# A change to a kernel

A Trainium2 kernel in raw Bass. Each change is traced through the code before it is run; then its result is given, and at the end why.

## The inputs

From the reference program:

~~~python
kernel_name = 'mk_xattn_ffn_d1_seqx_r4_925c16'
~~~

The reference program's inputs, by name, type and shape:

~~~text
x: float32 [32, 128, 1024]
ctx_1024: float32 [32, 128, 256]
L0_xattn_Wq: float32 [128, 128]
L0_xattn_Wk: float32 [128, 128]
L0_xattn_Wv: float32 [128, 128]
L0_xattn_Wskip: float32 [128, 128]
L0_ffn_qweight: int32 [512, 1024]
L0_ffn_scales: float32 [1024, 1]
L0_ffn_zeros: float32 [1024, 1]
L0_ffn_bias: float32 [1024]
~~~

## The kernel

This version passes the check below. Parts that the changes do not touch are left out, as marked.

~~~python
import numpy as np
import concourse.bass as bass
from concourse import mybir
from contextlib import ExitStack
F32 = mybir.dt.float32
F32R = mybir.dt.float32r
F16 = mybir.dt.float16
BF16 = mybir.dt.bfloat16
I32 = mybir.dt.int32
ALU = mybir.AluOpType
ACT = mybir.ActivationFunctionType
AX = mybir.AxisListType
def xattn_ffn_program(nc, x, ctx_in, wq, wk, wv, wskip, qweight, scales, zeros, bias, out):
    B, C, N = x.shape
    M = ctx_in.shape[2]
    OUT = qweight.shape[1]
    P = nc.NUM_PARTITIONS
    HALF = 512
    HALVES = N // HALF
    NT = N // P
    MT = M // P
    CHUNKS = 4
    TPC = NT // CHUNKS
    KT = N // P
    QT = qweight.shape[0] // P
    ZT = OUT // P
    EPS = 1e-5
    XN_SCALE = 1024.0
    P_SCALE = 2.0 ** 14
    V_TOP = 2.0 ** 15
    TINY = 1e-10
    SM_SCALE = 1.0 / float(np.sqrt(np.float32(C)))
    ZERO, SCALE, RECIP, QUOT, SPLIT, PRODS, REM, TMP, WORK, TERMS = 0, 1, 2, 3, 4, 8, 12, 13, 14, 16
    PARTS, ROWS = 3, 16
    ROUND = float(2 ** 23)
    es = ExitStack()
    with es:
        def sb(name, shape, dt=F32):
            return es.enter_context(nc.sbuf_tensor("sb_" + name, shape, dt))
        def pb(name, shape, dt=F32):
            return es.enter_context(nc.psum_tensor("ps_" + name, shape, dt))
        def sem(name):
            return es.enter_context(nc.semaphore("s_" + name))
        def sems(name, n):
            return [sem(f"{name}{k}") for k in range(n)]
        wq_sb, wk_sb, wv_sb, wskip_sb = (sb(n, [C, C]) for n in ("wq", "wk", "wv", "wskip"))
        KEY, VAL, SKIP = range(3)
# ... lines 48 to 84 left out
        st1, st2 = (sb(n, [P, HALVES, 6]) for n in ("st1", "st2"))
        mv1, mv2 = (sb(n, [P, 2]) for n in ("mv1", "mv2"))
        rstd1 = sb("rstd1", [P, 2])
        ve1, ve2, rstd2, nb2, rs2 = (sb(n, [P, 1]) for n in ("ve1", "ve2", "rstd2", "nb2", "rs2"))
        ps_e = [pb(f"e{k}", [P, TPC, M]) for k in range(2)]
        ps_o = [pb(f"o{k}", [P, HALF]) for k in range(HALVES)]
        ps_kv = pb("kv", [P, 2 * M])
# ... lines 92 to 104 left out
        xc_done, xchi_done, xclo_done = (sem(n) for n in ("xc", "xchi", "xclo"))
        amax_done, kv_done, t_step, kvhi_done, kvlo_done = (sem(n) for n in ("amax", "kv", "t_step", "kvhi", "kvlo"))
        scores_done, max_done, exp_done = sems("scores", CHUNKS), sems("max", CHUNKS), sems("exp", CHUNKS)
        rsum_done, norm_done = sems("rsum", CHUNKS), sems("norm", CHUNKS)
        phi_done, plo_done, pt_loaded = sems("phi", HALVES), sems("plo", HALVES), sems("pt_loaded", HALVES)
        attn_done, x1_done = sems("attn", HALVES), sems("x1", HALVES)
        st2_done, mv2_done, ve2_done, rstd2_done = (sem(n) for n in ("st2", "mv2", "ve2", "rstd2"))
        nb2_done, xn_done, xnhi_done, xnlo_done = (sem(n) for n in ("nb2", "xn", "xnhi", "xnlo"))
        last_lo_done, last_hi_loaded = sem("last_lo"), sem("last_hi_loaded")
        rs_step, rs_done = sem("rs_step"), sem("rs")
        xnt_loaded = sems("xnt_loaded", 2)
        y_done, prod_done, out_done = sems("y", HALVES), sems("prod", HALVES), sems("out", HALVES)
        def ran(b, back=0):
            return 0 <= b - back < B
        def nth(k, slots, per=16):
            return (k // slots + 1) * per
        def run_steps(step, first):
            for t in range(first, B + 3):
                step(t)
# ... lines 124 to 126 left out
            def load_x(k):
                sp.dma_start(x_sb[:, k % 4, :], x[k, :, :]).then_inc(x_loaded[k % 4], 16)
            def load_ctx(k):
                sp.dma_start(ctx_sb[:, k % 2, :], ctx_in[k, :, :]).then_inc(ctx_loaded[k % 2], 16)
# ... lines 131 to 142 left out
            def turn_probs(b, h):
                sp.wait_ge(phi_done[h], b + 1)
                if ran(b, 1):
                    sp.wait_ge(attn_done[h], b)
                sp.dma_start_transpose(pt_hi[:, h, :, :].rearrange("m k (t n) -> m (k t) n", n=P),
                                       p_hi[:, h, :, :].rearrange("n k m -> n (k m)")).then_inc(pt_loaded[h], 16)
                sp.wait_ge(plo_done[h], b + 1)
                sp.dma_start_transpose(pt_lo[:, h, :, :].rearrange("m k (t n) -> m (k t) n", n=P),
                                       p_lo[:, h, :, :].rearrange("n k m -> n (k m)")).then_inc(pt_loaded[h], 16)
# ... lines 152 to 165 left out
            def step(t):
                b, a, c = t, t - 1, t - 3
                if ran(c):
                    for h in range(HALVES):
                        cols = slice(h * HALF, (h + 1) * HALF)
                        sp.wait_ge(out_done[h], c + 1)
                        sp.dma_start(out[c, :, cols], o_sb[:, c % 2, cols]).then_inc(stored[c % 2], 16)
                if ran(t + 3):
                    sp.wait_ge(kv_done, t + 2)
                    load_ctx(t + 3)
                    sp.wait_ge(x1_done[1], a + 1)
                    load_x(t + 3)
                if ran(b):
                    turn_probs(b, 0)
                    turn_probs(b, 1)
                if ran(a):
                    turn_xn(a)
# ... lines 183 to 202 left out
        def _(pool):
# ... lines 204 to 216 left out
            def write_out(c, h):
                pool.wait_ge(prod_done[h], c + 1)
                if ran(c, 2) and h == 0:
                    pool.wait_ge(stored[c % 2], nth(c - 2, 2, 32))
                cols = slice(h * HALF, (h + 1) * HALF)
                pool.tensor_tensor(o_sb[:, c % 2, cols], prod[:, h, :], x1[:, c % 3, cols],
                                   ALU.add).then_inc(out_done[h], 1)
            def normalise(b, j):
                pool.wait_ge(rsum_done[j], b + 1)
                for t in range(TPC):
                    last = pool.tensor_scalar(prob[:, j, t, :], prob[:, j, t, :], rsum[:, j, t:t + 1], P_SCALE,
                                              ALU.mult, ALU.mult)
                last.then_inc(norm_done[j], 1)
            def inverse_std1(m):
                pool.wait_ge(ve1_done, m + 1)
                if ran(m, 2):
                    pool.wait_ge(kvlo_done, m - 1)
                pool.tensor_tensor(rstd1[:, m % 2:m % 2 + 1], ve1[:, :], neg_half[:, :],
                                   ALU.pow).then_inc(rstd1_done, 1)
            def centred_lo(n, h):
                if h == 0:
                    pool.wait_ge(xchi_done, n)
                cols = slice(h * HALF, (h + 1) * HALF)
                pool.tensor_tensor(xc_lo[:, n % 3, cols], xc[:, cols], xc_hi[:, n % 3, cols].bitcast(F32),
                                   ALU.subtract).then_inc(xclo_done, 1)
            def inverse_std2(a):
                pool.wait_ge(ve2_done, a + 1)
                if ran(a, 1):
                    pool.wait_ge(xn_done, a)
                pool.tensor_tensor(rstd2[:, :], ve2[:, :], neg_half[:, :], ALU.pow).then_inc(rstd2_done, 1)
                pool.wait_ge(rstd2_done, a + 1)
                pool.tensor_scalar(nb2[:, :], mv2[:, 0:1], rstd2[:, :], -1.0, ALU.mult,
                                   ALU.mult).then_inc(nb2_done, 1)
            def split_row_sum(a):
                part = xn_lo[:, KT, :].bitcast(BF16)
                pool.wait_ge(xn_done, a + 1)
                if a == 0:
                    pool.wait_ge(seed_made, 4)
                else:
                    pool.wait_ge(xnt_loaded[(a - 1) % 2], nth(a - 1, 2, 32))
                pool.tensor_copy(part[:, 0:3], rs2[:, 0:1].broadcast_to((P, 3))).then_inc(rs_step, 1)
                pool.wait_ge(rs_step, 3 * a + 1)
                pool.tensor_tensor(rs_rest[:, :], rs2[:, :], part[:, 0:1], ALU.subtract).then_inc(rs_step, 1)
                pool.wait_ge(rs_step, 3 * a + 2)
                pool.tensor_copy(part[:, 3:5], rs_rest[:, 0:1].broadcast_to((P, 2))).then_inc(rs_step, 1)
                pool.wait_ge(rs_step, 3 * a + 3)
                pool.tensor_tensor(part[:, 5:6], rs_rest[:, :], part[:, 3:4], ALU.subtract).then_inc(rs_done, 1)
            def xn_low(a):
                pool.wait_ge(xnhi_done, a + 1)
                for k in (0, KT // 2) if a < B - 1 else (0,):
                    last = pool.tensor_tensor(xn_lo[:, k:k + KT // 2, :], xn[:, k:k + KT // 2, :],
                                              xn_hi[:, k:k + KT // 2, :], ALU.subtract)
                last.then_inc(xnlo_done, 1)
            zp_count = [0]
            def link(ins):
                zp_count[0] += 1
                ins.then_inc(zp_step, 1)
                pool.wait_ge(zp_step, zp_count[0])
            def zp(k, n=1):
                return zp_sb[:, k:k + n, :]
            def split(hi, lo, v, tmp):
                link(pool.tensor_scalar(tmp, v, 4097.0, None, ALU.mult))
                link(pool.tensor_tensor(hi, tmp, v, ALU.subtract))
                link(pool.tensor_tensor(hi, tmp, hi, ALU.subtract))
                link(pool.tensor_tensor(lo, v, hi, ALU.subtract))
            def zero_point_quotient():
                pool.wait_ge(zs_loaded, 48)
                split(zp(SPLIT + 2), zp(SPLIT + 3), zp(SCALE), zp(TMP))
                pool.wait_ge(recip_done, 1)
                link(pool.tensor_tensor(zp(QUOT), zp(ZERO), zp(RECIP), ALU.mult))
                split(zp(SPLIT), zp(SPLIT + 1), zp(QUOT), zp(TMP))
            def zero_point_remainder():
                link(pool.tensor_tensor(zp(PRODS, 4).rearrange("p (u v) t -> p u v t", v=2),
                                        zp(SPLIT, 2).unsqueeze(2).broadcast_to((P, 2, 2, ZT)),
                                        zp(SPLIT + 2, 2).unsqueeze(1).broadcast_to((P, 2, 2, ZT)), ALU.mult))
                for k in range(4):
                    link(pool.tensor_tensor(zp(REM), zp(REM if k else ZERO), zp(PRODS + k), ALU.subtract))
                link(pool.tensor_tensor(zp(TMP), zp(REM), zp(RECIP), ALU.mult))
                link(pool.tensor_tensor(zp(QUOT), zp(QUOT), zp(TMP), ALU.add))
            def zero_point_rounding():
                size, sign, small = zp(WORK), zp(WORK + 1), zp(TMP)
                link(pool.tensor_scalar(sign, zp(QUOT), 0.0, 2.0, ALU.is_ge, ALU.mult))
                link(pool.tensor_scalar(sign, sign, 1.0, None, ALU.subtract))
                link(pool.tensor_tensor(size, zp(QUOT), sign, ALU.mult))
                link(pool.tensor_scalar(small, size, ROUND, None, ALU.is_lt))
                link(pool.tensor_scalar(size, size, ROUND, None, ALU.add))
                link(pool.tensor_scalar(size, size, ROUND, None, ALU.subtract))
                link(pool.tensor_tensor(size, size, sign, ALU.mult))
                link(pool.tensor_tensor(size, size, zp(QUOT), ALU.subtract))
                link(pool.tensor_tensor(size, size, small, ALU.mult))
                link(pool.tensor_tensor(zp(QUOT), zp(QUOT), size, ALU.add))
            def seed_sources():
                link(pool.tensor_scalar(zp(TERMS), zp(QUOT), -1.0 / XN_SCALE, None, ALU.mult))
                link(pool.tensor_tensor(zp(TERMS + 1), bias_sb[:, :].unsqueeze(1), zp(RECIP), ALU.mult))
                part = [term_parts[:, k, :, :] for k in range(PARTS)]
                link(pool.tensor_copy(part[0], zp(TERMS, 2)))
                link(pool.tensor_tensor(zp(WORK, 2), zp(TERMS, 2), part[0], ALU.subtract))
                link(pool.tensor_copy(part[1], zp(WORK, 2)))
                link(pool.tensor_tensor(part[2], zp(WORK, 2), part[1], ALU.subtract))
                for first, n, term in ((0, 3, 0), (3, 2, 0), (5, 1, 0), (6, 3, 1)):
                    pool.tensor_copy(seed_src[:, :, first:first + n],
                                     term_parts[:, 0:n, term, :].rearrange("p k t -> p t k")).then_inc(src_done, 1)
            def run_in():
                inverse_std1(0)
                zero_point_quotient()
                inverse_std1(1)
                normalise(0, 0)
                normalise(0, 1)
                centred_lo(1, 0)
                normalise(0, 2)
                centred_lo(1, 1)
                normalise(0, 3)
                zero_point_remainder()
                inverse_std1(2)
                normalise(1, 0)
                centred_lo(2, 0)
                normalise(1, 1)
                centred_lo(2, 1)
                zero_point_rounding()
                inverse_std1(3)
                normalise(1, 2)
                normalise(1, 3)
                inverse_std2(0)
                seed_sources()
                split_row_sum(0)
                xn_low(0)
            def step(t):
                m, n, b, a, q, c = t + 2, t + 1, t, t - 1, t - 2, t - 3
                if 0 <= c < B - 1:
                    write_out(c, 1)
                if ran(b):
                    normalise(b, 0)
                if ran(m):
                    inverse_std1(m)
                if ran(n):
                    centred_lo(n, 0)
                if ran(b):
                    normalise(b, 1)
                    normalise(b, 2)
                if ran(n):
                    centred_lo(n, 1)
                if ran(a):
                    inverse_std2(a)
                if ran(b):
                    normalise(b, 3)
                if ran(q) and a < B - 1:
                    write_out(q, 0)
                if ran(a):
                    split_row_sum(a)
                    xn_low(a)
                if ran(q) and a >= B - 1:
                    write_out(q, 0)
            run_in()
            run_steps(step, 2)
        @block.scalar
        def _(act):
            for dst, src in ((wk_sb, wk), (wq_sb, wq)):
                act.dma_start(dst[:, :], src).then_inc(wkq_loaded, 16)
            for dst, src in ((zp_sb[:, ZERO, :], zeros), (zp_sb[:, SCALE, :], scales), (bias_sb[:, :], bias)):
                act.dma_start(dst, src.rearrange("a (p t) -> (a p) t", t=ZT)).then_inc(zs_loaded, 16)
            def keep_projections():
                act.wait_ge(proj_done, 2)
                for k in (VAL, SKIP):
                    act.activation(proj[:, k, :], ps_m[:, (k - VAL) * C:(k - VAL + 1) * C], ACT.Copy,
                                   scale=(1.0, -1.0)[k - VAL]).then_inc(proj_kept, 1)
            def centre(n):
                act.wait_ge(mv1_done, n + 1)
                if ran(n, 1):
                    act.wait_ge(xclo_done, HALVES * n)
                act.activation(xc[:, :], x_sb[:, n % 4, :], ACT.Identity, bias=mv1[:, 0:1],
                               scale=-1.0).then_inc(xc_done, 1)
            def centred_hi(n):
                act.wait_ge(xc_done, n + 1)
                if ran(n, 3):
                    act.wait_ge(attn_done[1], n - 2)
                act.activation(xc_hi[:, n % 3, :], xc[:, :], ACT.Copy).then_inc(xchi_done, 1)
            def first_centred_hi(h):
                cols = slice(h * HALF, (h + 1) * HALF)
                act.wait_ge(xc_done, 1)
                act.activation(xc_hi[:, 0, cols], xc[:, cols], ACT.Copy).then_inc(xchi0_done, 1)
            def keys_hi(n):
                if n == 0:
                    act.wait_ge(k0_done, 1)
                    act.wait_ge(rstd1_done, 1)
                    act.activation(k_hi[:, 0, :], ps_o[1][:, 0:M], ACT.Copy,
                                   scale=rstd1[:, 0:1]).then_inc(khi_done, 1)
                    return
                if n == 1:
                    act.wait_ge(k1_done, 1)
                else:
                    act.wait_ge(kv_done, n + 1)
                act.wait_ge(rstd1_done, n + 1)
                if ran(n, 2):
                    act.wait_ge(scores_done[3], n - 1)
                act.activation(k_hi[:, n % 2, :], (ps_y[0] if n == 1 else ps_kv)[:, 0:M], ACT.Copy,
                               scale=rstd1[:, n % 2:n % 2 + 1]).then_inc(khi_done, 1)
            def values_hi(n):
                act.wait_ge(t_step, 4 * (n + 1))
                act.wait_ge(kv_done, n + 1)
                if ran(n, 3):
                    act.wait_ge(attn_done[1], n - 2)
                act.activation(wsk_hi[:, n % 3, :], proj[:, SKIP, :], ACT.Copy, scale=sk_scale[:, :])
                act.activation(v_hi[:, n % 3, :], ps_kv[:, M:2 * M], ACT.Copy,
                               scale=v_scale[:, :]).then_inc(kvhi_done, 1)
            def exps(b, j):
                act.wait_ge(max_done[j], b + 1)
                if ran(b, 1):
                    act.wait_ge(plo_done[j // 2], b)
                for t in range(TPC):
                    done = act.activation(prob[:, j, t, :], ps_e[j % 2][:, t, :], ACT.Exp,
                                          bias=neg_max[:, j, t:t + 1], accum_out=esum[:, j, t:t + 1])
                done.then_inc(exp_done[j], 1)
            def probs_hi(b, h):
                act.wait_ge(norm_done[2 * h], b + 1)
                act.wait_ge(norm_done[2 * h + 1], b + 1)
                if ran(b, 1):
                    act.wait_ge(pt_loaded[h], 32 * b)
                act.activation(p_hi[:, h, :, :].rearrange("n k (t m) -> n k t m", m=P),
                               prob[:, 2 * h:2 * h + 2, :, :].rearrange("n j t (k m) -> n k (j t) m", m=P),
                               ACT.Copy).then_inc(phi_done[h], 1)
            def apply_norm2(a):
                act.wait_ge(nb2_done, a + 1)
                if ran(a, 1):
                    act.wait_ge(xnlo_done, a)
                    act.wait_ge(rs_done, a)
                act.activation(xn[:, :, :].rearrange("c (t e) r -> c t e r", e=2),
                               x1[:, a % 3, :].rearrange("c (t r e) -> c t e r", e=2, r=P),
                               ACT.Identity, bias=nb2[:, :], scale=rstd2[:, :],
                               accum_out=rs2[:, :]).then_inc(xn_done, 1)
            def xn_high(a):
                act.wait_ge(xn_done, a + 1)
                if ran(a, 1):
                    act.wait_ge(xnt_loaded[(a - 1) % 2], nth(a - 1, 2, 32))
                act.activation(xn_hi[:, :, :], xn[:, :, :], ACT.Copy).then_inc(xnhi_done, 1)
            def unpack(k):
                act.wait_ge(nib_done, k + 1)
                act.activation(wf[:, 2 * k, :], nib_sb[:, k % 2, :], ACT.Copy, scale=1.0 / XN_SCALE)
                act.activation(wf[:, 2 * k + 1, :], q_sb[:, k, :], ACT.Copy,
                               scale=1.0 / XN_SCALE).then_inc(wf_done, 1)
            def run_in():
                centre(0)
                first_centred_hi(0)
                keys_hi(0)
                first_centred_hi(1)
                keep_projections()
                centre(1)
                exps(0, 0)
                exps(0, 1)
                keys_hi(1)
                centred_hi(1)
                exps(0, 2)
                probs_hi(0, 0)
                exps(0, 3)
                values_hi(0)
                exps(1, 0)
                probs_hi(0, 1)
                centre(2)
                exps(1, 1)
                centred_hi(2)
                values_hi(1)
                unpack(0)
                exps(1, 2)
                probs_hi(1, 0)
                exps(1, 3)
                unpack(1)
                keys_hi(2)
                values_hi(2)
                probs_hi(1, 1)
                apply_norm2(0)
                xn_high(0)
            def step(t):
                n, b, a = t + 1, t, t - 1
                if ran(n):
                    centre(n)
                if ran(b):
                    exps(b, 0)
                if ran(n):
                    keys_hi(n)
                    values_hi(n)
                    centred_hi(n)
                if ran(b):
                    exps(b, 1)
                if t == 2:
                    unpack(2)
                if ran(b):
                    exps(b, 2)
                    probs_hi(b, 0)
                if t == 2:
                    unpack(3)
                if ran(b):
                    exps(b, 3)
                if ran(a):
                    apply_norm2(a)
                if ran(b):
                    probs_hi(b, 1)
                if ran(a):
                    xn_high(a)
            run_in()
            run_steps(step, 2)
        @block.vector
        def _(dve):
            def scale_weights():
                dve.wait_ge(wvs_loaded, 32)
                dve.tensor_reduce(wsum[:, :], wv_sb[:, :], AX.X, ALU.add,
                                  apply_absolute_value=True).then_inc(w_step, 1)
                dve.wait_ge(w_step, 1)
                dve.tensor_scalar(wmax[:, :], wsum[:, :], TINY, None, ALU.max).then_inc(w_step, 1)
                dve.wait_ge(w_step, 2)
                dve.reciprocal(rw[:, :], wmax[:, :]).then_inc(w_step, 1)
                dve.tensor_scalar(w_inv[:, :], wmax[:, :], 1.0 / P_SCALE, None, ALU.mult).then_inc(w_step, 1)
                dve.wait_ge(w_step, 4)
                for w in (wv_sb, wskip_sb):
                    dve.tensor_scalar(w[:, :], w[:, :], rw[:, :], None, ALU.mult).then_inc(w_scaled, 1)
            def stats1(m, h):
                if h == 0:
                    dve.wait_ge(x_loaded[m % 4], nth(m, 4))
                last = dve.bn_stats(st1[:, h, :], x_sb[:, m % 4, h * HALF:(h + 1) * HALF])
                if h == HALVES - 1:
                    last.then_inc(st1_done, 1)
            def aggregate1(m):
                dve.wait_ge(st1_done, m + 1)
                if ran(m, 1):
                    dve.wait_ge(xc_done, m)
                dve.bn_aggr(mv1[:, :], st1[:, :, :]).then_inc(mv1_done, 1)
            def variance1(m):
                dve.wait_ge(mv1_done, m + 1)
                if ran(m, 1):
                    dve.wait_ge(rstd1_done, m)
                dve.tensor_scalar(ve1[:, :], mv1[:, 1:2], EPS, 1.0, ALU.add, ALU.mult).then_inc(ve1_done, 1)
            def context_max(m):
                dve.wait_ge(ctx_loaded[m % 2], nth(m, 2))
                if ran(m, 2):
                    dve.wait_ge(kv_done, m - 1)
                dve.tensor_reduce(amax[:, m % 2:m % 2 + 1], ctx_sb[:, m % 2, :], AX.X, ALU.max,
                                  apply_absolute_value=True).then_inc(amax_done, 1)
            def value_scale(n):
                dve.wait_ge(kv_done, n + 1)
                dve.tensor_scalar(t_scale[:, :], ps_m[:, HALF - 1:HALF], TINY, 1.0 / V_TOP, ALU.max,
                                  ALU.mult).then_inc(t_step, 1)
                dve.wait_ge(t_step, 4 * n + 1)
                dve.reciprocal(v_scale[:, :], t_scale[:, :]).then_inc(t_step, 1)
                dve.tensor_scalar(o_scale[:, n % 3:n % 3 + 1], t_scale[:, :], w_inv[:, :], None,
                                  ALU.mult).then_inc(t_step, 1)
                dve.wait_ge(t_step, 4 * n + 3)
                dve.wait_ge(rstd1_done, n + 1)
                dve.tensor_scalar(sk_scale[:, :], v_scale[:, :], rstd1[:, n % 2:n % 2 + 1], P_SCALE, ALU.mult,
                                  ALU.mult).then_inc(t_step, 1)
            def keep_key():
                dve.wait_ge(key_done, 1)
                dve.tensor_scalar(proj[:, KEY, :], ps_o[0][:, 0:C], -SM_SCALE, None, ALU.mult).then_inc(key_kept, 1)
            def first_centred_lo(h):
                cols = slice(h * HALF, (h + 1) * HALF)
                dve.wait_ge(xchi0_done, h + 1)
                dve.tensor_tensor(xc_lo[:, 0, cols], xc[:, cols], xc_hi[:, 0, cols].bitcast(F32),
                                  ALU.subtract).then_inc(xclo_done, 1)
            def keys_lo(n):
                src = (ps_o[1], ps_y[0], ps_kv)[min(n, 2)]
                if n == 2:
                    dve.wait_ge(kvhi_done, 3)
                dve.wait_ge(khi_done, n + 1)
                dve.scalar_tensor_tensor(k_lo[:, n % 2, :], src[:, 0:M], rstd1[:, n % 2:n % 2 + 1],
                                         k_hi[:, n % 2, :].bitcast(F32), ALU.mult, ALU.subtract).then_inc(klo_done, 1)
            def values_lo(n):
                dve.wait_ge(kvhi_done, n + 1)
                dve.scalar_tensor_tensor(wsk_lo[:, n % 3, :], proj[:, SKIP, :], sk_scale[:, :],
                                         wsk_hi[:, n % 3, :].bitcast(F32), ALU.mult, ALU.subtract)
                dve.scalar_tensor_tensor(v_lo[:, n % 3, :], ps_kv[:, M:2 * M], v_scale[:, :],
                                         v_hi[:, n % 3, :], ALU.mult, ALU.subtract).then_inc(kvlo_done, 1)
            def row_max(b, j):
                dve.wait_ge(scores_done[j], b + 1)
                dve.tensor_reduce(neg_max[:, j, :], ps_e[j % 2][:, :, :], AX.X, ALU.max,
                                  negate=True).then_inc(max_done[j], 1)
            def invert(b, j):
                dve.wait_ge(exp_done[j], b + 1)
                dve.reciprocal(rsum[:, j, :], esum[:, j, :]).then_inc(rsum_done[j], 1)
            def probs_lo(b, h):
                dve.wait_ge(phi_done[h], b + 1)
                dve.tensor_tensor(p_lo[:, h, :, :].rearrange("n k (t m) -> n k t m", m=P),
                                  prob[:, 2 * h:2 * h + 2, :, :].rearrange("n j t (k m) -> n k (j t) m", m=P),
                                  p_hi[:, h, :, :].rearrange("n k (t m) -> n k t m", m=P),
                                  ALU.subtract).then_inc(plo_done[h], 1)
            def residual(a, h):
                cols = slice(h * HALF, (h + 1) * HALF)
                dve.wait_ge(attn_done[h], a + 1)
                if ran(a, 3) and h == 0:
                    dve.wait_ge(out_done[1], a - 2)
                dve.scalar_tensor_tensor(x1[:, a % 3, cols], ps_o[h][:, :], o_scale[:, a % 3:a % 3 + 1],
                                         x_sb[:, a % 4, cols], ALU.mult, ALU.add).then_inc(x1_done[h], 1)
            def stats2(a, h):
                dve.wait_ge(x1_done[h], a + 1)
                last = dve.bn_stats(st2[:, h, :], x1[:, a % 3, h * HALF:(h + 1) * HALF])
                if h == HALVES - 1:
                    last.then_inc(st2_done, 1)
            def aggregate2(a):
                dve.wait_ge(st2_done, a + 1)
                if ran(a, 1):
                    dve.wait_ge(nb2_done, a)
                dve.bn_aggr(mv2[:, :], st2[:, :, :]).then_inc(mv2_done, 1)
                dve.wait_ge(mv2_done, a + 1)
                dve.tensor_scalar(ve2[:, :], mv2[:, 1:2], EPS, XN_SCALE ** -2, ALU.add,
                                  ALU.mult).then_inc(ve2_done, 1)
            def scale_product(q, h):
                dve.wait_ge(y_done[h], q + 1)
                if ran(q, 1):
                    dve.wait_ge(out_done[h], q)
                elif h == 0:
                    dve.wait_ge(row_loaded, 16)
                dve.tensor_tensor(prod[:, h, :], ps_y[h][:, :], scale_row[:, h * HALF:(h + 1) * HALF],
                                  ALU.mult).then_inc(prod_done[h], 1)
            def last_low():
                dve.wait_ge(xnhi_done, B)
                dve.tensor_tensor(xn_lo[:, KT // 2:KT, :], xn[:, KT // 2:, :], xn_hi[:, KT // 2:, :],
                                  ALU.subtract).then_inc(last_lo_done, 1)
            def last_out():
                cols = slice(HALF, 2 * HALF)
                dve.wait_ge(prod_done[1], B)
                dve.wait_ge(stored[(B - 1) % 2], nth(B - 3, 2, 32))
                dve.tensor_tensor(o_sb[:, (B - 1) % 2, cols], prod[:, 1, :], x1[:, (B - 1) % 3, cols],
                                  ALU.add).then_inc(out_done[1], 1)
            def nibbles(k):
                dve.wait_ge(q_loaded[k], 16)
                if k >= 2:
                    dve.wait_ge(wf_done, k - 1)
                dve.tensor_scalar(nib_sb[:, k % 2, :], q_sb[:, k, :], 15, None, ALU.bitwise_and)
                dve.tensor_scalar(q_sb[:, k, :], q_sb[:, k, :], 4, 15, ALU.logical_shift_right,
                                  ALU.bitwise_and).then_inc(nib_done, 1)
            def scale_inverse():
                dve.wait_ge(zs_loaded, 48)
                dve.reciprocal(zp_sb[:, RECIP, :], zp_sb[:, SCALE, :]).then_inc(recip_done, 1)
            def seed_rows():
                dve.wait_ge(rows_turned, 1)
                dve.wait_ge(seed_made, 4)
                dve.tensor_copy(seed_w[0:ROWS, :].rearrange("m (p t) -> m p t", t=ZT),
                                ps_y[0][0:ROWS, :].bitcast(BF16).rearrange("m (t p) -> m p t", p=P)).then_inc(rows_done, 1)
            def run_in():
                stats1(0, 0)
                stats1(0, 1)
                aggregate1(0)
                variance1(0)
                keep_key()
                context_max(0)
                scale_weights()
                first_centred_lo(0)
                keys_lo(0)
                first_centred_lo(1)
                scale_inverse()
                stats1(1, 0)
                stats1(1, 1)
                aggregate1(1)
                row_max(0, 0)
                variance1(1)
                context_max(1)
                row_max(0, 1)
                invert(0, 0)
                value_scale(0)
                invert(0, 1)
                keys_lo(1)
                row_max(0, 2)
                row_max(0, 3)
                invert(0, 2)
                stats1(2, 0)
                probs_lo(0, 0)
                invert(0, 3)
                row_max(1, 0)
                stats1(2, 1)
                aggregate1(2)
                values_lo(0)
                variance1(2)
                row_max(1, 1)
                probs_lo(0, 1)
                invert(1, 0)
                value_scale(1)
                nibbles(0)
                residual(0, 0)
                invert(1, 1)
                context_max(2)
                values_lo(1)
                row_max(1, 2)
                row_max(1, 3)
                stats2(0, 0)
                nibbles(1)
                invert(1, 2)
                stats1(3, 0)
                stats1(3, 1)
                aggregate1(3)
                variance1(3)
                value_scale(2)
                residual(0, 1)
                probs_lo(1, 0)
                invert(1, 3)
                stats2(0, 1)
                aggregate2(0)
                keys_lo(2)
                values_lo(2)
                context_max(3)
                nibbles(2)
                probs_lo(1, 1)
            def step(t):
                m, n, b, a, q, c = t + 2, t + 1, t, t - 1, t - 2, t - 3
                if ran(c):
                    scale_product(c, 1)
                if c == B - 1:
                    last_out()
                if ran(b):
                    row_max(b, 0)
                if ran(n):
                    value_scale(n)
                if t == 2:
                    nibbles(3)
                if ran(m):
                    stats1(m, 0)
                    stats1(m, 1)
                    aggregate1(m)
                if ran(b):
                    invert(b, 0)
                if ran(m):
                    variance1(m)
                if ran(a):
                    residual(a, 0)
                if ran(b):
                    row_max(b, 1)
                    row_max(b, 2)
                if t == 2:
                    seed_rows()
                if ran(a):
                    stats2(a, 0)
                if ran(b):
                    invert(b, 1)
                if ran(n):
                    keys_lo(n)
                    values_lo(n)
                if ran(b):
                    invert(b, 2)
                if ran(a):
                    residual(a, 1)
                if ran(b):
                    row_max(b, 3)
                if ran(a):
                    stats2(a, 1)
                    aggregate2(a)
                if ran(b):
                    invert(b, 3)
                    probs_lo(b, 0)
                if ran(m):
                    context_max(m)
                if ran(q):
                    scale_product(q, 0)
                if a == B - 1:
                    last_low()
                if ran(b):
                    probs_lo(b, 1)
            run_in()
            run_steps(step, 2)
        @block.tensor
        def _(pe):
            HI_LO = ((0, 0), (0, 1), (1, 0))
            wsk_p, xc_p, k_p, v_p = (wsk_hi, wsk_lo), (xc_hi, xc_lo), (k_hi, k_lo), (v_hi, v_lo)
            pt_p, xnt_p = (pt_hi, pt_lo), (xnt_hi, xnt_lo)
            pe.wait_ge(wkq_loaded, 32)
            pe.matmul(ps_o[0][:, 0:C], wk_sb[:, :], wq_sb[:, :], start=True, stop=True).then_inc(key_done, 1)
            pe.wait_ge(key_kept, 1)
            pe.wait_ge(ctx_loaded[0], 16)
            pe.matmul(ps_o[1][:, 0:M], proj[:, KEY, :], ctx_sb[:, 0, :], start=True, stop=True).then_inc(k0_done, 1)
            pe.wait_ge(ident_made, 2)
            pe.wait_ge(w_scaled, 2)
            pe.transpose(ps_m[:, 0:C], wv_sb[:, :], ident[:, :]).then_inc(proj_done, 1)
            pe.transpose(ps_m[:, C:2 * C], wskip_sb[:, :], ident[:, :]).then_inc(proj_done, 1)
            def turn_seed_rows():
                pe.wait_ge(src_done, 4)
                pe.wait_ge(ident_made, 3)
                for t in range(ZT):
                    last = pe.transpose(ps_y[0][0:ROWS, :].bitcast(BF16)[:, t * P:(t + 1) * P], seed_src[:, t, :],
                                        ident16[:, :])
                last.then_inc(rows_turned, 1)
            def scores(b, j):
                if j == 0:
                    pe.wait_ge(klo_done, b + 1)
                if j % (CHUNKS // HALVES) == 0:
                    pe.wait_ge(xclo_done, HALVES * b + 1 + j // (CHUNKS // HALVES))
                if j >= 2:
                    pe.wait_ge(exp_done[j - 2], b + 1)
                elif ran(b, 1):
                    pe.wait_ge(exp_done[j + 2], b)
                for t in range(TPC):
                    cols = slice((j * TPC + t) * P, (j * TPC + t + 1) * P)
                    for i, (s, m) in enumerate(HI_LO):
                        last = pe.matmul(ps_e[j % 2][:, t, :], xc_p[s][:, b % 3, cols], k_p[m][:, b % 2, :],
                                         start=i == 0, stop=i == 2)
                last.then_inc(scores_done[j], 1)
            def keys_values(n):
                pe.wait_ge(ctx_loaded[n % 2], nth(n, 2))
                pe.wait_ge(amax_done, n + 1)
                if ran(n, 1):
                    pe.wait_ge(kvlo_done, n)
                pe.matmul(ps_m[:, HALF - 1:HALF], ones[:, :], amax[:, n % 2:n % 2 + 1], start=True, stop=True)
                if n > 1:
                    pe.matmul(ps_kv[:, 0:M], proj[:, KEY, :], ctx_sb[:, n % 2, :], start=True, stop=True)
                for t in range(MT):
                    last = pe.matmul(ps_kv[:, M + t * P:M + (t + 1) * P], ctx_sb[:, n % 2, t * P:(t + 1) * P],
                                     proj[:, VAL, :], start=True, stop=True)
                last.then_inc(kv_done, 1)
            def second_keys():
                pe.wait_ge(ctx_loaded[1], 16)
                pe.matmul(ps_y[0][:, 0:M], proj[:, KEY, :], ctx_sb[:, 1, :], start=True, stop=True).then_inc(k1_done, 1)
            def skip_attend(a, h):
                cols = slice(h * HALF, (h + 1) * HALF)
                if ran(a, 1):
                    pe.wait_ge(x1_done[h], a)
                for i, (s, m) in enumerate(HI_LO):
                    pe.matmul(ps_o[h][:, :], wsk_p[s][:, a % 3, :], xc_p[m][:, a % 3, cols], start=i == 0, stop=False)
                pe.wait_ge(pt_loaded[h], 32 * (a + 1))
                for k in range(MT):
                    for i, (s, m) in enumerate(HI_LO):
                        last = pe.matmul(ps_o[h][:, :], v_p[s][:, a % 3, k * P:(k + 1) * P], pt_p[m][:, h, k, :],
                                         start=False, stop=k == MT - 1 and i == 2)
                last.then_inc(attn_done[h], 1)
            def ffn_product(q, h, s, kt):
                pe.matmul(ps_y[h][:, :], xnt_p[s][:, q % 2, kt, :], wf[:, kt, h * HALF:(h + 1) * HALF],
                          start=kt == 0 and s == 0, stop=False)
            def ffn_terms(q, h):
                pe.matmul(ps_y[h][:, :], xnt_lo[:, q % 2, KT, :].bitcast(BF16), seed_w[:, h * HALF:(h + 1) * HALF],
                          start=False, stop=True).then_inc(y_done[h], 1)
            def ffn_ready(q, h):
                if ran(q, 1):
                    pe.wait_ge(prod_done[h], q)
                else:
                    pe.wait_ge(rows_done, 1)
            def ffn(q, h):
                par = q % 2
                if h == 0:
                    pe.wait_ge(xnt_loaded[par], nth(q, 2, 32))
                ffn_ready(q, h)
                for kt in range(KT):
                    if q == 0 and h == 0 and kt % 2 == 0:
                        pe.wait_ge(wf_done, kt // 2 + 1)
                    for s in range(2):
                        ffn_product(q, h, s, kt)
                ffn_terms(q, h)
            def last_ffn():
                q = B - 1
                for s in range(2):
                    if s == 0:
                        pe.wait_ge(last_hi_loaded, 16)
                    else:
                        pe.wait_ge(xnt_loaded[q % 2], nth(q, 2, 32) - 16)
                    for h in range(HALVES):
                        if s == 0:
                            ffn_ready(q, h)
                        for kt in range(KT):
                            ffn_product(q, h, s, kt)
                        if s == 1:
                            ffn_terms(q, h)
            def run_in():
                scores(0, 0)
                scores(0, 1)
                pe.wait_ge(proj_kept, 2)
                keys_values(0)
                second_keys()
                scores(0, 2)
                scores(0, 3)
                scores(1, 0)
                scores(1, 1)
                keys_values(1)
                skip_attend(0, 0)
                scores(1, 2)
                scores(1, 3)
                keys_values(2)
                skip_attend(0, 1)
            def step(t):
                n, b, a, q = t + 1, t, t - 1, t - 2
                if ran(b):
                    scores(b, 0)
                if ran(n):
                    keys_values(n)
                if ran(a):
                    skip_attend(a, 0)
                if t == 2:
                    turn_seed_rows()
                if ran(b):
                    scores(b, 1)
                    scores(b, 2)
                if ran(a):
                    skip_attend(a, 1)
                if ran(b):
                    scores(b, 3)
                if q == B - 1:
                    last_ffn()
                elif ran(q):
                    ffn(q, 0)
                    ffn(q, 1)
            run_in()
            run_steps(step, 2)
_INS = ["x", "ctx_1024", "L0_xattn_Wq", "L0_xattn_Wk", "L0_xattn_Wv", "L0_xattn_Wskip",
        "L0_ffn_qweight", "L0_ffn_scales", "L0_ffn_zeros", "L0_ffn_bias"]
def kernel(**inputs):
    import concourse.bacc as bacc
    from concourse.bass_utils import run_bass_kernel_spmd
    nc = bacc.Bacc("TRN2", target_bir_lowering=False, num_devices=1)
    arrays, args = {}, []
    for name in _INS:
        a = np.ascontiguousarray(inputs[name])
        if name in ("L0_ffn_scales", "L0_ffn_zeros", "L0_ffn_bias"):
            a = a.reshape(1, -1)
        arrays[f"in_{name}_dram"] = a
        args.append(nc.dram_tensor(f"in_{name}_dram", a.shape, mybir.dt.from_np(a.dtype), kind="ExternalInput").ap())
    shape = inputs["x"].shape
    out = nc.dram_tensor("out_dram", shape, mybir.dt.float32, kind="ExternalOutput").ap()
    xattn_ffn_program(nc, *args, out)
    r = run_bass_kernel_spmd(nc, [arrays], core_ids=[0])
    return r.results[0]["out_dram"]
~~~

## The check

Each version is built for the chip and then run in the instruction-level simulator with its race detector on. The run must end, and the outputs must be finite and agree with the reference within bounds. A version can fail by a data race, a semaphore race, a deadlock, NaN or inf, wrong values, a read of memory that it has not written, or a refusal by the build. The simulator fills memory that was never written with NaN and refuses most reads of bytes that still belong to an earlier tile. The race detector takes semaphore waits and drains, with what follows from them, as order. Queue order serves between TensorE's matmuls and transposes, except in the row-tile case below; on another engine it does not order a compute instruction's write after an earlier compute instruction's read, whatever the distance. It also counts as data races, when nothing orders them, two engines on one PSUM bank and 32-partition quadrant, reads included; two matmuls from different row tiles of one tiling mode into one bank and quadrant; and two Pool instructions in which different Q7 cores both read or both write the same 16 partitions, the cores being counted from each operand's start partition. A wait on an engine's compute instruction covers its earlier compute instructions. Most reads of SBUF or PSUM bytes last written under another tensor's name are refused, padding included.

## Change 1, to the kernel above

~~~diff
--- before.py
+++ after.py
@@ -244,9 +244,6 @@
                 if ran(a, 1):
                     pool.wait_ge(xn_done, a)
                 pool.tensor_tensor(rstd2[:, :], ve2[:, :], neg_half[:, :], ALU.pow).then_inc(rstd2_done, 1)
-                pool.wait_ge(rstd2_done, a + 1)
-                pool.tensor_scalar(nb2[:, :], mv2[:, 0:1], rstd2[:, :], -1.0, ALU.mult,
-                                   ALU.mult).then_inc(nb2_done, 1)
             def split_row_sum(a):
                 part = xn_lo[:, KT, :].bitcast(BF16)
                 pool.wait_ge(xn_done, a + 1)
@@ -352,12 +349,12 @@
                     centred_lo(n, 0)
                 if ran(b):
                     normalise(b, 1)
-                    normalise(b, 2)
                 if ran(n):
                     centred_lo(n, 1)
                 if ran(a):
                     inverse_std2(a)
                 if ran(b):
+                    normalise(b, 2)
                     normalise(b, 3)
                 if ran(q) and a < B - 1:
                     write_out(q, 0)
@@ -488,19 +485,20 @@
                 n, b, a = t + 1, t, t - 1
                 if ran(n):
                     centre(n)
-                if ran(b):
-                    exps(b, 0)
                 if ran(n):
                     keys_hi(n)
                     values_hi(n)
+                if ran(b):
+                    exps(b, 0)
+                if ran(n):
                     centred_hi(n)
                 if ran(b):
                     exps(b, 1)
                 if t == 2:
                     unpack(2)
                 if ran(b):
+                    probs_hi(b, 0)
                     exps(b, 2)
-                    probs_hi(b, 0)
                 if t == 2:
                     unpack(3)
                 if ran(b):
@@ -615,6 +613,12 @@
                 dve.wait_ge(mv2_done, a + 1)
                 dve.tensor_scalar(ve2[:, :], mv2[:, 1:2], EPS, XN_SCALE ** -2, ALU.add,
                                   ALU.mult).then_inc(ve2_done, 1)
+            def negated_mean2(a):
+                dve.wait_ge(rstd2_done, a + 1)
+                if ran(a, 1):
+                    dve.wait_ge(xn_done, a)
+                dve.tensor_scalar(nb2[:, :], mv2[:, 0:1], rstd2[:, :], -1.0, ALU.mult,
+                                  ALU.mult).then_inc(nb2_done, 1)
             def scale_product(q, h):
                 dve.wait_ge(y_done[h], q + 1)
                 if ran(q, 1):
@@ -707,6 +711,7 @@
                 stats2(0, 1)
                 aggregate2(0)
                 keys_lo(2)
+                negated_mean2(0)
                 values_lo(2)
                 context_max(3)
                 nibbles(2)
@@ -717,46 +722,47 @@
                     scale_product(c, 1)
                 if c == B - 1:
                     last_out()
-                if ran(b):
-                    row_max(b, 0)
                 if ran(n):
                     value_scale(n)
                 if t == 2:
                     nibbles(3)
                 if ran(m):
                     stats1(m, 0)
+                if ran(b):
+                    row_max(b, 0)
+                if ran(m):
                     stats1(m, 1)
                     aggregate1(m)
+                    variance1(m)
+                if ran(n):
+                    keys_lo(n)
                 if ran(b):
                     invert(b, 0)
-                if ran(m):
-                    variance1(m)
+                    row_max(b, 1)
+                if ran(n):
+                    values_lo(n)
                 if ran(a):
                     residual(a, 0)
                 if ran(b):
-                    row_max(b, 1)
+                    invert(b, 1)
+                if ran(a):
+                    stats2(a, 0)
+                    residual(a, 1)
+                if ran(b):
                     row_max(b, 2)
                 if t == 2:
                     seed_rows()
                 if ran(a):
-                    stats2(a, 0)
-                if ran(b):
-                    invert(b, 1)
-                if ran(n):
-                    keys_lo(n)
-                    values_lo(n)
-                if ran(b):
-                    invert(b, 2)
-                if ran(a):
-                    residual(a, 1)
-                if ran(b):
-                    row_max(b, 3)
-                if ran(a):
                     stats2(a, 1)
                     aggregate2(a)
                 if ran(b):
+                    row_max(b, 3)
+                    invert(b, 2)
+                if ran(a):
+                    negated_mean2(a)
+                if ran(b):
+                    probs_lo(b, 0)
                     invert(b, 3)
-                    probs_lo(b, 0)
                 if ran(m):
                     context_max(m)
                 if ran(q):
@@ -818,12 +824,13 @@
             def second_keys():
                 pe.wait_ge(ctx_loaded[1], 16)
                 pe.matmul(ps_y[0][:, 0:M], proj[:, KEY, :], ctx_sb[:, 1, :], start=True, stop=True).then_inc(k1_done, 1)
-            def skip_attend(a, h):
+            def skip(a, h):
                 cols = slice(h * HALF, (h + 1) * HALF)
                 if ran(a, 1):
                     pe.wait_ge(x1_done[h], a)
                 for i, (s, m) in enumerate(HI_LO):
                     pe.matmul(ps_o[h][:, :], wsk_p[s][:, a % 3, :], xc_p[m][:, a % 3, cols], start=i == 0, stop=False)
+            def attend(a, h):
                 pe.wait_ge(pt_loaded[h], 32 * (a + 1))
                 for k in range(MT):
                     for i, (s, m) in enumerate(HI_LO):
@@ -877,27 +884,31 @@
                 scores(1, 0)
                 scores(1, 1)
                 keys_values(1)
-                skip_attend(0, 0)
+                skip(0, 0)
+                attend(0, 0)
                 scores(1, 2)
                 scores(1, 3)
                 keys_values(2)
-                skip_attend(0, 1)
+                skip(0, 1)
+                attend(0, 1)
             def step(t):
                 n, b, a, q = t + 1, t, t - 1, t - 2
-                if ran(b):
-                    scores(b, 0)
                 if ran(n):
                     keys_values(n)
-                if ran(a):
-                    skip_attend(a, 0)
+                if ran(b):
+                    scores(b, 0)
+                if ran(a):
+                    skip(a, 0)
+                    skip(a, 1)
+                if ran(b):
+                    scores(b, 1)
                 if t == 2:
                     turn_seed_rows()
-                if ran(b):
-                    scores(b, 1)
+                if ran(a):
+                    attend(a, 0)
+                    attend(a, 1)
+                if ran(b):
                     scores(b, 2)
-                if ran(a):
-                    skip_attend(a, 1)
-                if ran(b):
                     scores(b, 3)
                 if q == B - 1:
                     last_ffn()
~~~

### Trace

1. Hunks in order.
- Pool `inverse_std2`: loses the `rstd2_done` wait and the `nb2` op with its `nb2_done` increment.
- Pool `step`: `normalise(b, 2)` moves behind `centred_lo(n, 1)` and `inverse_std2(a)`.
- ScalarE `step`: `keys_hi(n)`, `values_hi(n)` go ahead of `exps(b, 0)`; `probs_hi(b, 0)` goes ahead of `exps(b, 2)`. Touches `ps_kv`, `ps_e`, `khi_done`, `kvhi_done`, `exp_done`.
- VectorE: new `negated_mean2` (`mv2`, `rstd2`, `nb2`, `nb2_done`), called in `run_in` after `keys_lo(2)` and in `step`.
- VectorE `step`: reordered; `keys_lo(n)` now stands before `invert(b, 0)`, `values_lo(n)` after `row_max(b, 1)`; both residuals come earlier.
- TensorE: `skip_attend` splits into `skip` and `attend`; `keys_values(n)` precedes `scores(b, 0)`; both skips precede `scores(b, 1)`; both attends follow it. Touches `ps_o`, `ps_kv`, `ps_m`.

2. Does `negated_mean2` have its operands and order? Its inputs are SBUF `[P, 1]` fp32 operands, legal on VectorE. `dve.wait_ge(rstd2_done, a + 1)` orders the read of `rstd2`. `mv2` was written before: `aggregate2` waits `mv2_done, a + 1`. The write of `nb2` against `apply_norm2(a-1)` is held by `dve.wait_ge(xn_done, a)`. The next `aggregate2` still waits `nb2_done, a`, and the next `inverse_std2` waits `xn_done, a`, which follows `nb2_done`. For a = 0, 1 and B-1 the count is one increment per trip. Closed.

3. Can the removed Pool block leave its readers short? `apply_norm2` waits `nb2_done, a + 1`, now met from VectorE. `split_row_sum` waits `xn_done`. No other printed reader of `nb2` exists. In `run_in`, `negated_mean2(0)` waits for Pool's `inverse_std2(0)`, which waits for `ve2_done` of the earlier `aggregate2(0)`; `keys_lo(2)` ahead of it waits `kvhi_done, 3`, and ScalarE issues `values_hi(2)` before `apply_norm2(0)`. No cycle there.

4. Can the new step order deadlock? Take t = 2 (n = 3, b = 2, a = 1, m = 4).
- TensorE `keys_values(3)` waits `amax_done` 4 (`context_max(3)` in run_in) and `kvlo_done` 3 (`values_lo(2)` in run_in).
- VectorE `value_scale(3)` then has `kv_done` 4. ScalarE `keys_hi(3)` waits `kv_done` 4, `rstd1_done` 4 and `scores_done[3]` 2, all earlier. `values_hi(3)` waits `t_step` 16 from `value_scale(3)`.
- `scores(2, 0)` lets `row_max(2, 0)` run, then `exps(2, 0)`, `invert(2, 0)`, `row_max(2, 1)`, `exps(2, 1)`, `invert(2, 1)`.
- `probs_hi(2, 0)` needs `normalise(2, 0)` and `normalise(2, 1)`; the latter stands behind `centred_lo(3, 0)`, fed by `centred_hi(3)` ahead of `exps(2, 1)`.
- `residual(1, 0/1)` needs the attends, which wait on transposes of batch 1. `row_max(2, 2)` needs `exp_done[0]` 3, already given. `inverse_std2(1)` needs `aggregate2(1)`, ahead of `row_max(2, 3)`.
- `seed_rows` needs `turn_seed_rows`, fed by Pool's run_in `seed_sources`.
A middle trip repeats this with indices advanced; at the end the `ran` guards drop both sides together. No cycle appears in printed lines; parts of the SP queue are left out.

5. Does `value_scale(n)` overwrite what is still being read? `v_scale`, `sk_scale` and `t_scale` were read by `values_lo(n-1)` and `values_hi(n-1)`; it waits `kv_done, n + 1`, and TensorE's `keys_values(n)` waits `kvlo_done, n`, which follows `kvhi_done`. `o_scale` slot n % 3 was read by `residual(n-3, 1)`; `stats2(n-3, 1)` waited its `x1_done[1]` one step earlier. Closed.

6. Are `skip`'s reads ready at their earlier place? `skip(1, 1)` waits `x1_done[1]` 1, so `ps_o[1]` is free. `wsk_lo[:, 1]` is covered by `kvlo_done`, waited in `keys_values`. `xc_lo` of batch 1 is covered by earlier `scores` waits. Each `ps_o[h]` is its own bank, so `start=i == 0` of one half does not clear the other half's bits. Closed.

7. Who else is on `ps_kv` when `keys_lo(n)` reads it? For n = 3, `src = (ps_o[1], ps_y[0], ps_kv)[min(n, 2)]` is `ps_kv`, read through `src[:, 0:M]`. On ScalarE, `values_hi(n)` reads `ps_kv[:, M:2 * M]`. Two `ps_e` tensors of `[P, 2, M]`, two `ps_o`, two `ps_y` and `ps_m` leave room in eight banks only if `ps_kv` (2M fp32) is one bank, so M is at most 256 and both reads fall in one bank and in all the same quadrants. The Trainium skill's PSUM page counts ScalarE-read against VectorE-read in one bank and quadrant as a collision, even at disjoint columns.

8. Is `values_hi(3)` ordered before `keys_lo(3)`? Its own waits are `if n == 2: dve.wait_ge(kvhi_done, 3)`, which n = 3 skips, and `dve.wait_ge(khi_done, n + 1)`. `khi_done` 4 is raised by `keys_hi(3)`, the ScalarE work before `values_hi(3)`, so it says nothing of the latter.

9. Could an earlier VectorE wait bring it? In the old order `invert(b, 1)` stood ahead of `keys_lo(n)`; its `exp_done[1], b + 1` comes from an instruction behind `values_hi(n)` on ScalarE, and that covered it. Now ahead of `keys_lo(3)` stand: `value_scale(3)` (`kv_done`, `rstd1_done`), `stats1(4)` (`x_loaded`), `row_max(2, 0)` (`scores_done[0]` 3), `aggregate1(4)` (`xc_done` 4, from `centre(3)`, before `keys_hi(3)`) and `variance1(4)`. `scores(2, 0)` waits `klo_done` 3, `xclo_done` 5 and `exp_done[2]` 2, none of which follows `values_hi(3)`. `invert(2, 0)`, which would cover it, now comes after.

10. Is the reverse order given, `keys_lo(3)` before `values_hi(3)`? `values_hi` waits `t_step` 16 (raised by `value_scale(3)`, before `keys_lo(3)`), `kv_done` 4 and `attn_done[1]` 1. None follows `klo_done` 4. So the two reads are unordered, and both become ready right after `keys_hi(3)`. n = 3 exists, since `run_in` handles batch 3 unconditionally; every later n repeats it.

11. Remaining places. Row maxima and exponentials on `ps_e[j % 2]` stay chained by `max_done` and `exp_done`. `normalise(b, 2)` keeps its own `rsum_done` wait. `probs_hi(b, 0)` keeps its `norm_done` and `pt_loaded` waits. `values_lo(n)` still waits `kvhi_done, n + 1`, so only `keys_lo` lost its cover.

12. Forecast: the values would stay right in a simulator without collision effects, and no deadlock shows. The fault is the ScalarE/VectorE pair on the `ps_kv` bank, `values_hi(n)` against `keys_lo(n)` from n = 3 on, with no chain either way. The race detector should report a data race first.

Verdict before the run: it fails with a data race (chance of passing: 4 in 100).

### Result

The version failed with a data race.

~~~text
PsumBankConflict: PSUM bank conflict (core 0): DVE READ(ps_kv) and the earlier Activation READ(ps_kv) both use PSUM bank 4, partitions 0-31, and nothing orders them: the earlier instruction is Activation instruction #53 and engine DVE is only synchronized with Activation instructions through #51.
Prior Instruction I-2222 : ACT Activation out=[dt.float16@sb_v_hi_set:[[768, 128], [1, 256]]] in=[dt.float32@ps_kv_set+256:[[512, 128], [1, 256]], 0, dt.float32@sb_v_scale_set:[[1, 128], [1, 1]], 0] func=ActivationFunctionType.Copy  update:S[s_kvhi]++1
Current Instruction I-3781 : DVE TensorScalarPtr wait:S[s_khi]>=4 out=[dt.float32r@sb_k_lo_set+256:[[512, 128], [1, 256]]] in=[dt.float32@ps_kv_set:[[512, 128], [1, 256]], dt.float32@sb_rstd1_set+1:[[2, 128], [1, 1]], dt.float32@sb_k_hi_set+256:[[512, 128], [1, 256]]] op0=AluOpType.mult reverse0=False op1=AluOpType.subtract reverse1=False apply_transpose=False is_tensor_scalar_addr=False is_scalar_tensor_tensor=True is_tensor_tensor_scan=False negate_second_output=False  update:S[s_klo]++1
~~~

## Trying a fix

Steps 7 to 10 already found this fault. Activation I-2222 is `values_hi(3)` reading `ps_kv+256`, instruction #53; DVE I-3781 is `keys_lo(3)`, whose `s_khi` wait reaches only #51. The repair can supply a `kvhi_done` wait for every `n` from 2 on.

~~~diff
--- before.py
+++ after.py
@@ -570,6 +570,6 @@
             def keys_lo(n):
                 src = (ps_o[1], ps_y[0], ps_kv)[min(n, 2)]
-                if n == 2:
-                    dve.wait_ge(kvhi_done, 3)
+                if n >= 2:
+                    dve.wait_ge(kvhi_done, n + 1)
                 dve.wait_ge(khi_done, n + 1)
                 dve.scalar_tensor_tensor(k_lo[:, n % 2, :], src[:, 0:M], rstd1[:, n % 2:n % 2 + 1],
~~~

Each `keys_lo(n)` that reads `ps_kv` now follows `values_hi(n)`, which raises `kvhi_done` once per batch. The new risk is a cycle, but `values_hi(n)` needs only `value_scale(n)`, ahead of `keys_lo(n)` on VectorE, `kv_done`, and an attend of an earlier step. The moved `skip`, `residual` and `negated_mean2` calls keep their orders when recounted, so a second hidden fault is unlikely; the left-out SP lines leave some doubt. Chance of passing: 90 in 100.

The patched version passed the check.

The run confirms that a `kvhi_done` wait in `keys_lo(n)` removes the reported conflict and that no further fault stops this version in the simulator; the patched version was not run on a chip. The patch cures the fault, because `kvhi_done` is raised by the `v_hi` activation that reads `ps_kv`. It gives up only the overlap of `keys_lo(n)` with `values_hi(n)`; the rest of the change stays.

## Why change 1 failed

The rule comes from the check's text and the Trainium skill's PSUM page: two engines may not use one PSUM bank and 32-partition quadrant unordered, reads included. Before the change, `invert(b, 1)` ahead of `keys_lo(n)` protected the pair through `exp_done[1]`. On a chip, the page measures such read pairs raising `PSUM_COLLISION` and returning wrong data; whether these two overlap in time there was not run.

The trace in hindsight. The forecast was right. Steps 8 and 9 decided it: the n = 2 guard, then the lost cover of `invert(b, 1)`.

Step 1 is false in "both residuals come earlier": only `residual(a, 1)` moves up, while `residual(a, 0)`, which stood ahead of `row_max(b, 1)`, now stands behind it and behind `keys_lo(n)` and `values_lo(n)`.

Step 5 is false in "`v_scale`, `sk_scale` and `t_scale` were read by `values_lo(n-1)` and `values_hi(n-1)`": `t_scale` is read inside `value_scale` alone, by the reciprocal and by the `o_scale` product, and `dve.wait_ge(t_step, 4 * n + 3)` covers those reads.

Step 9's list leaves out `nibbles(3)`, whose waits (`q_loaded[3]`, `wf_done` 2) bring no cover.

Step 10 goes too far in "both become ready right after `keys_hi(3)`": `keys_lo(3)` also stands behind `row_max(2, 0)`, `aggregate1(4)` and `variance1(4)`, and `values_hi(3)` also needs `t_step` 16. The two reads are unordered all the same.

Step 7 inferred the single bank from left-out declarations of `ps_y` and `ps_m`; the message confirms the shared bank. Step 4 left the partly unprinted SP queue open; the patched version's pass settles that in the simulator.

To carry over. When a reorder moves one engine's access to PSUM ahead of a wait on another engine's work, check every access of that other engine to the same bank and quadrant, reads and disjoint columns included. A wait guarded for one index, such as `if n == 2`, can show that other trips rely on a different wait ahead of it in the queue.
